# A change to a kernel

A Trainium2 kernel in raw Bass. Each change is traced through the code before it is run; then its result is given, and at the end why.

## The inputs

From the reference program:

~~~python
kernel_name = 'mk_perceiver_d1_seqx_r4_3e5853'
~~~

The reference program's inputs, by name, type and shape:

~~~text
x: float32 [16, 64, 256]
ctx_1024: float32 [16, 256, 256]
mask_BxS2_bk0: bool [16, 256]
L0_xattn_Wq: float32 [256, 256]
L0_xattn_Wkv: float32 [256, 512]
L0_xattn_Wproj: float32 [256, 256]
L0_xattn_bproj: float32 [256]
L0_attn_norm_w: float32 [256]
L0_attn_norm_b: float32 [256]
L0_attn_in_proj_w: float32 [1024, 256]
L0_attn_conv_w: float32 [512, 1, 4]
L0_attn_conv_b: float32 [512]
L0_attn_x_proj_w: float32 [33, 512]
L0_attn_dt_w: float32 [512, 1]
L0_attn_dt_b: float32 [512]
L0_attn_A_log: float32 [512, 16]
L0_attn_D_skip: float32 [512]
L0_attn_out_proj_w: float32 [256, 512]
L0_ffn_w_gate: float32 [1024, 256]
L0_ffn_w_up: float32 [1024, 256]
L0_ffn_w_down: float32 [256, 1024]
~~~

## The kernel

This version passes the check below. Parts that the changes do not touch are left out, as marked.

~~~python
from contextlib import ExitStack
import concourse.bass as bass
from concourse import mybir
ALU = mybir.AluOpType
ACT = mybir.ActivationFunctionType
AX = mybir.AxisListType.X
F32 = mybir.dt.float32
BF16 = mybir.dt.bfloat16
U8 = mybir.dt.uint8
P = 128
B, L, D = 16, 64, 256
LK = 256
H, HD = 16, 16
KD = D // P
NT = B * L // P
TK = 2 * LK
UNITS = 8
DI, DS, DC = 512, 16, 4
NC = DI // P
TG = 512
NG = B * L // TG
SG = TG // L
FI = 1024
NFI = FI // P
EPS = 1e-5
HUGE = 3.4028234663852886e38
QSCALE = HD ** -0.5
MAGIC = 12582912.0
VEC_CONVW, VEC_CONVB, VEC_DTW, VEC_DTB, VEC_D, VEC_ALOG, VEC_NW, VEC_NB = 0, 16, 20, 24, 28, 32, 96, 98
# ... lines 30 to 34 left out
NH, GT = 2, TG // P
HN = DS // NH
HU = 2 * HN * L
NHU = NG * NC * NH * GT
NSLOT = NG * NC * NH
RING_H, RING_X = 4, 5
LAG_ACC = 3
PE, ACTE, DVE, POOL, SP = "tensor", "scalar", "vector", "pool", "sync"
# ... lines 43 to 51 left out
class Tile:
    def __init__(self, i, c):
        self.i, self.c, self.par = i, c, c % 2
        self.t = i * 2 + c
        self.half = i + c // 2
    def step(self, n):
        return Tile(self.i, self.c + n)
def build(nc, x, ctx_t, mask, wq, wkv, wproj, bproj, vecs, cons, win, wall, wout, wg, wu, wd, out):
    with ExitStack() as ctx:
        def sb(name, shape, dt=F32):
            return ctx.enter_context(nc.sbuf_tensor(name, shape, dt))
        from_one = {e: [] for e in (PE, ACTE, DVE, POOL, SP)}
        def sem(name, by=None):
            s = ctx.enter_context(nc.semaphore(name))
            if by is not None:
                from_one[by].append(s)
            return s
# ... lines 69 to 71 left out
        identb = sb("identb", [P, P], BF16)
        eps = sb("eps", [P, 1])
        neg_half = sb("neg_half", [P, 1])
        resid = sb("resid", [P, NT, D])
# ... lines 76 to 103 left out
        wgq = sb("wgq", [P, KD, FI], BF16)
        wuq = sb("wuq", [P, KD, FI], BF16)
        wdq = sb("wdq", [P, NFI, D], BF16)
        wsum = sb("wsum", [P, 3])
        wmean = sb("wmean", [P, 3])
        winv = sb("winv", [P, 3])
        both = sb("both", [P, 26624])
# ... lines 111 to 120 left out
        wkv_sb = first_use(22528, 1024).rearrange("p (k n) -> p k n", k=KD)
        wq_sb = first_use(23552, 512).rearrange("p (k n) -> p k n", k=KD)
        mask_sb = first_use(24064, 1024).bitcast(U8)
        xn1 = first_use(25088, 256)
        xn1t = first_use(25344, 256).rearrange("p (k t) -> p k t", k=KD)
        wproj_sb = first_use(25600, 512).rearrange("p (k n) -> p k n", k=KD)
# ... lines 127 to 130 left out
        h_sb = both[:, 20480:24576].rearrange("p (k n) -> p k n", k=RING_H)
        ut = both[:, 24576:26624].rearrange("p (i s d) -> p i s d", i=2, s=SG)
        f_h = [u_sb[:, k, 0:D] for k in range(2)]
        f_hi = [u_sb[:, k, D:2 * D] for k in range(2)]
# ... lines 135 to 149 stand in the diff
        def bank(k, n=1):
            return ps[:, 512 * k:512 * (k + n)]
        o_ps = bank(4)
        o_view = o_ps.rearrange("p (g r q) -> p g r q", g=4, r=2)
# ... lines 154 to 161 left out
        ln_stats = [sem(f"ln_stats{n}", DVE) for n in range(3)]
        ln_mv = [sem(f"ln_mv{n}", DVE) for n in range(3)]
        ln_ve = [sem(f"ln_ve{n}", POOL) for n in range(3)]
        ln_rstd = [sem(f"ln_rstd{n}", POOL) for n in range(3)]
        ln_out = [sem(f"ln_out{n}", DVE) for n in range(3)]
        xb_ready = sem("xb_ready", POOL)
        x1t_ready, x1t_sb = sem("x1t_ready", PE), sem("x1t_sb", ACTE)
        q_ready, q2_ready = sem("q_ready", PE), sem("q2_ready", DVE)
        k_ready = [sem("k_ready0", PE), sem("k_ready1", PE)]
        k_sb = [sem("k_sb0", ACTE), sem("k_sb1", DVE)]
        v_ready = [sem("v_ready0", PE), sem("v_ready1", PE)]
        v_in_sb = [sem("v_in_sb0", ACTE), sem("v_in_sb1", DVE)]
        maskf_ready = sem("maskf_ready", DVE)
        s_ready = sem("s_ready", PE)
        masked = sem("masked", DVE)
        expd = sem("expd", ACTE)
        rden_ready = sem("rden_ready", DVE)
        normed = sem("normed", POOL)
        pt_ready = sem("pt_ready", PE)
        pt_in_sb = [sem("pt_in_sb0", ACTE), sem("pt_in_sb1", DVE)]
        pv_done = sem("pv_done", PE)
        o_even_ready, att_ready = sem("o_even_ready", DVE), sem("att_ready", DVE)
        proj_ready, y1_ready = sem("proj_ready", PE), sem("y1_ready", DVE)
        resid_ready = sem("resid_ready", POOL)
        x3t_ready, xnt_ready = sem("x3t_ready", PE), sem("xnt_ready", ACTE)
        w_abs, w_sum, w_mean = sem("w_abs", ACTE), sem("w_sum"), sem("w_mean")
        w_inv, w_step = sem("w_inv"), sem("w_step")
        a_exp, a_ready = sem("a_exp"), sem("a_ready")
        inproj_ready, z_sb = sem("inproj_ready", PE), sem("z_sb", ACTE)
        conv_step, xc_ready = sem("conv_step", DVE), sem("xc_ready", ACTE)
        z_silu = sem("z_silu", ACTE)
        pr_ready, bsb_ready = sem("pr_ready", PE), sem("bsb_ready", ACTE)
        bounced, dt_loaded, delta_ready = sem("bounced"), sem("dt_loaded"), sem("delta_ready", ACTE)
        bt_ready, bt_sb, bd_ready = sem("bt_ready", PE), sem("bt_sb", DVE), sem("bd_ready", POOL)
        u_ready, ut_ready = sem("u_ready", POOL), sem("ut_ready", PE)
        ut_dve, ut_act = sem("ut_dve", DVE), sem("ut_act", ACTE)
        c_loaded = [sem(f"c_loaded{n}") for n in range(NH * GT)]
        da_zero, da_ready = sem("da_zero", POOL), sem("da_ready", ACTE)
        db_ready, h_ready = sem("db_ready", PE), sem("h_ready", DVE)
# ... lines 201 to 211 stand in the diff
        N_FIRST, N_LOADED, N_LOADED2 = 16 * 3, 16 * 5, 16 * 3
        N_CONSTS, N_LATE_CONSTS = 4, 4 + 1 + NC
        def count(n):
            return (max(n, 0) if isinstance(n, int) else n) + 1
        def start(eng, name):
            for s in from_one[name]:
                eng.sem_inc(s, 1)
        def lagged(tile, u, lag, first, fn, only=None):
            v = u - lag
            if v >= UNITS or v < 0 and first:
                return
            if only is None or v % UNITS in only:
                fn(tile if v >= 0 else tile.step(-1), v % UNITS)
        def over_tiles(eng, body):
            body(Tile(0, 0), True, False, None)
            for i in range((NT - 4) // 2):
                body(Tile(i, 1), False, False, None)
                body(Tile(i, 2), False, False, None)
            body(Tile(0, NT - 3), False, False, "sum")
            body(Tile(0, NT - 2), False, False, "round")
            body(Tile(0, NT - 1), False, True, None)
        class Half:
            def __init__(self, hu):
                self.hu, self.g, self.idx = hu, hu // (NC * NH * GT), hu // (NH * GT)
                self.c, self.nh, self.tt = self.idx % NC, hu // GT % NH, hu % GT
                self.slot = hu // GT
# ... lines 238 to 310 stand in the diff
            start(sp, SP)
            sp.dma_start(wkv_sb[:], wkv.rearrange("(k p) n -> p k n", p=P)).then_inc(loaded_kv, 16)
            def load_ctx(tile):
                sp.wait_ge(v_ready[1], count(tile.t - 1))
                sp.dma_start(ctx_sb[:, tile.par], ctx_t[bass.ds(tile.t, 1)].rearrange("a p k n -> (a p) k n")
                             ).then_inc(ctx_loaded[tile.par], 16)
            load_ctx(Tile(0, 0))
            sp.dma_start(mask_sb[:], mask).then_inc(loaded_mask, 16)
            sp.dma_start(resid[:, 1:], x[P:].rearrange("(t p) d -> p t d", p=P)).then_inc(loaded, 16)
            sp.dma_start(vec[:], vecs).then_inc(loaded, 16)
            load_ctx(Tile(0, 1))
# ... lines 322 to 324 left out
            for n, w in enumerate((wg, wu, wd)):
# ... lines 326 to 333 left out
            for g in range(NG):
# ... lines 335 to 337 left out
                sp.wait_ge(delta_ready, count(g * NC))
# ... lines 339 to 361 left out
        def _(pe):
            start(pe, PE)
            def scores(tile, u):
# ... lines 365 to 370 left out
                for bb in range(2):
                    for v in (u, u + 1):
                        rows = slice(32 * (v % 4), 32 * (v % 4) + 32)
                        mm = pe.matmul(bank(v % 2)[:, bb * LK:(bb + 1) * LK],
# ... lines 375 to 378 left out
            def turn_probs(tile, u):
                pe.wait_ge(normed, count(tile.t * 16 + (2 * u + 2)))
                pe.wait_ge(pt_in_sb[u % 2], count(tile.t * 4 + u // 2))
                for q in range(2):
                    for kt in range(2):
                        tr = pe.transpose(bank(2 + u % 2)[:, (q * 2 + kt) * P:(q * 2 + kt + 1) * P],
                                          sm[:, u, q * LK + kt * P:q * LK + (kt + 1) * P], ident)
                tr.then_inc(pt_ready, 1)
            def values(tile, u):
# ... lines 388 to 394 left out
                for bb in range(2):
                    for kt in range(2):
                        for j in range(4):
                            mm = pe.matmul(o_ps[32 * j:32 * j + 32, (hf * 2 + bb) * P:(hf * 2 + bb + 1) * P],
# ... lines 399 to 401 left out
            def keys(tile, hf):
# ... lines 403 to 407 left out
                for k in range(KD):
                    mm = pe.matmul(bank(6 - hf), wkv_sb[:, k, hf * P:(hf + 1) * P], ctx_sb[:, tile.par, k],
                                   start=k == 0, stop=k == KD - 1)
                mm.then_inc(k_ready[hf], 1)
            def queries_in(tile):
                pe.wait_ge(ln_out[0], count(tile.t + 1))
                pe.wait_ge(xnt_ready, count(tile.t * 2 - 4))
                for k in range(KD):
                    tr = pe.transpose(bank(7)[:, k * P:(k + 1) * P], xn1[:, k * P:(k + 1) * P], ident)
                tr.then_inc(x1t_ready, 1)
            def queries(tile):
                pe.wait_ge(x1t_sb, count(tile.t + 1))
                pe.wait_ge(k_sb[0], count(tile.t + 1))
                for hf in range(KD):
                    for k in range(KD):
                        mm = pe.matmul(bank(6)[:, hf * P:(hf + 1) * P], wq_sb[:, k, hf * P:(hf + 1) * P],
                                       xn1t[:, k], start=k == 0, stop=k == KD - 1)
                mm.then_inc(q_ready, 1)
            def vals(tile, bb):
# ... lines 427 to 430 left out
                for kt in range(2):
                    for k in range(KD):
                        mm = pe.matmul(bank(5 + bb)[:, kt * D:(kt + 1) * D],
# ... lines 434 to 522 left out
            def x_proj(g, c, k, free):
                pe.wait_ge(free[0], count(free[1]))
                pe.wait_ge(xc_ready, count(g * NC + c + 1))
                mm = pe.matmul(bank(k), wall_sb[:, c], xc[:, ring_x(g, c)], start=c == 0, stop=c == NC - 1)
                if c == NC - 1:
                    mm.then_inc(pr_ready, 1)
            def turn_b(g, k, free):
# ... lines 530 to 532 left out
                for s in range(SG):
                    for r in range(2):
                        out_v = bank(k)[L * r:L * (r + 1), 0:GT * DS].rearrange("p (t h s n) -> p t h s n", t=GT, h=NH, s=2)
                        mm = pe.matmul(out_v[:, s // 2, :, s % 2], bsb[:, s * L:(s + 1) * L], rows[:, :, r],
                                       start=True, stop=True)
                mm.then_inc(bt_ready, 1)
            def turn_u(i, half, k, free):
                pe.wait_ge(free[0], count(free[1]))
                pe.wait_ge(u_ready, count(i + 1))
                for s in range(4):
                    at = (half * 4 + s) * L
                    for r in range(2):
                        mm = pe.matmul(bank(k)[L * r:L * (r + 1), s * P:(s + 1) * P],
                                       u_sb[:, i % 2, at:at + L], ident, start=True, stop=True)
                mm.then_inc(ut_ready, 1)
            def seed(i):
# ... lines 549 to 556 left out
                for tt in range(GT):
                    mm = pe.matmul(bank(4 + i % 2)[:, tt * P:(tt + 1) * P],
# ... lines 559 to 561 left out
            def inflow(hu):
# ... lines 563 to 568 left out
                if e.idx in (2, 3):
                    pe.wait_ge(ut_act, count((e.idx - 2) * 2 + e.tt // 2 + 1))
                else:
                    pe.wait_ge(ut_dve, count((e.idx if e.idx < 2 else e.idx - 2) * 2 + e.tt // 2 + 1))
                pe.wait_ge(bd_ready, count(e.g * NH * GT + e.block + 1))
                for s in range(2):
                    for r in range(2):
                        out_v = bank(2 * (hu % 2) + r).rearrange("p (n s t) -> p n s t", s=2, t=L)
                        mm = pe.matmul(out_v[:, :, s], ut[L * r:L * (r + 1), e.idx % 2, 2 * e.tt + s],
                                       bd[L * r:L * (r + 1), e.nh, e.tt, s * HN // 2 * L:(s + 1) * HN // 2 * L],
                                       start=True, stop=True, skip_group_check=True)
                mm.then_inc(db_ready, 1)
            def accumulate(hu):
                e = Half(hu)
                pe.wait_ge(g_ready, count(hu + 1))
                for n in range(HN):
                    mm = pe.matmul(bank(4 + e.idx % 2)[:, e.tt * P:(e.tt + 1) * P], h_sb[:, hu % RING_H, n * P:(n + 1) * P], ident, start=False,
                                   stop=e.nh == NH - 1 and n == HN - 1, is_transpose=True, skip_group_check=True)
                mm.then_inc(y_acc, 1)
            def turn_gated(g, tt, k, free):
                pe.wait_ge(free[0], count(free[1]))
                pe.wait_ge(yz_ready, count(g * NC + NC))
                for c in range(NC):
                    tr = pe.transpose(bank(k)[:, c * P:(c + 1) * P], zst[:, g, tt, c * P:(c + 1) * P], ident)
                tr.then_inc(yzt_ready, 1)
            def out_proj(g, half, k, free):
                pe.wait_ge(free[0], count(free[1]))
                for tt in (2 * half, 2 * half + 1):
                    pe.wait_ge(yz_sb, count(g * GT + tt + 1))
                    for c in range(NC):
# ... lines 599 to 604 stand in the diff
            project(t7, False)
            turn_b(0, 3, (pt_in_sb[1], NT * 4))
            turn_u(0, 0, 6, (z_sb, NC))
# ... lines 608 to 610 left out
            for hu in range(NHU):
                inflow(hu)
                if hu >= LAG_ACC:
                    accumulate(hu - LAG_ACC)
                if hu == 4:
                    turn_u(1, 0, 6, (ut_dve, 1))
                if hu == 5:
                    turn_u(1, 1, 7, (ut_dve, 2))
                if hu == 7:
                    pe.wait_ge(ut_dve, count(3))
# ... lines 621 to 655 left out
                if hu == 40:
                    turn_u(6, 0, 7, (ut_dve, 7))
                    turn_u(6, 1, 6, (ut_dve, 8))
                if hu == 43:
                    turn_gated(0, 0, 7, (ut_dve, 9))
                    turn_gated(0, 1, 6, (ut_dve, 10))
                if hu == 44:
                    out_proj(0, 0, 7, (yz_sb, 1))
                if hu == 45:
                    turn_gated(0, 2, 6, (yz_sb, 2))
                if hu == 46:
                    turn_gated(0, 3, 7, (x2_ready, 2))
                if hu == 47:
                    out_proj(0, 1, 6, (yz_sb, 3))
                if hu == 49:
                    turn_u(7, 0, 7, (yz_sb, 4))
                if hu == 50:
# ... lines 673 to 681 stand in the diff
            act.dma_start(con[:], cons).then_inc(loaded_first, 16)
            act.dma_start(resid[:, 0], x[0:P]).then_inc(loaded_first, 16)
            act.dma_start(wq_sb[:], wq.rearrange("(k p) n -> p k n", p=P)).then_inc(loaded_first, 16)
            def copy_keys(tile):
                act.wait_ge(k_ready[0], count(tile.t + 1))
                act.wait_ge(s_ready, count(tile.t * 8 - 8))
                act.activation(kt_sb[:, tile.par, 0], bank(6), ACT.Copy).then_inc(k_sb[0], 1)
            def copy_vals(tile):
                act.wait_ge(v_ready[0], count(tile.t + 1))
                act.wait_ge(pv_done, count(tile.t * 2 - 2))
                act.activation(v_sb[:, tile.par, 0].rearrange("p k d -> p (k d)"), bank(5), ACT.Copy
                               ).then_inc(v_in_sb[0], 1)
            def copy_x1t(tile):
                act.wait_ge(x1t_ready, count(tile.t + 1))
                act.wait_ge(q_ready, count(tile.t))
                act.activation(xn1t[:].rearrange("p k t -> p (k t)"), bank(7)[:, 0:D], ACT.Copy).then_inc(x1t_sb, 1)
            def exps(tile, u):
                act.wait_ge(masked, count(tile.t * 16 + (2 * u + 2)))
                act.wait_ge(rden_ready, count(tile.t * 8 + (u - 7)))
                for q in range(2):
                    s = sm[:, u, q * LK:(q + 1) * LK]
                    act.activation(s, s, ACT.Exp, scale=-1.0, bias=negmax[:, u, q:q + 1],
                                   accum_out=den[:, u, q:q + 1]).then_inc(expd, 1)
# ... lines 705 to 709 left out
            def copy_xnt(tile, b=7):
                act.wait_ge(x3t_ready, count(tile.t + 1))
                for k in range(KD):
                    act.activation(xnt[:, k, bass.ds(tile.t * P, P)], bank(b)[:, k * P:(k + 1) * P], ACT.Identity,
                                   scale=vec[:, VEC_NW + k:VEC_NW + k + 1], bias=vec[:, VEC_NB + k:VEC_NB + k + 1]
                                   ).then_inc(xnt_ready, 1)
            def body(tile, first, last, weights):
                nxt, prev = tile.step(1), tile.step(-1)
# ... lines 718 to 757 left out
            def silu_gates(g):
                act.wait_ge(z_sb, count(g * NC + NC))
                gates = zst[:, g].rearrange("p t d -> p (t d)")
# ... lines 761 to 766 left out
            def softplus(g):
                act.wait_ge(dt_loaded, 16 * (g + 1))
                act.wait_ge(u_ready, count(g * NC))
                for c in range(NC):
                    act.activation(delta[:, ring_x(g, c)], dtb[:], ACT.Softplus,
                                   scale=vec[:, VEC_DTW + c:VEC_DTW + c + 1],
                                   bias=vec[:, VEC_DTB + c:VEC_DTB + c + 1]).then_inc(delta_ready, 1)
# ... lines 774 to 793 left out
            def copy_yz(g, tt, k):
                act.wait_ge(yzt_ready, count(g * GT + tt + 1))
                if g == 0 and tt < 2:
                    act.wait_ge(bt_ready, count(NG))
                    act.wait_ge(bounced, 16 * NG)
                    act.wait_ge(proj_ready, count(NT))
                else:
                    act.wait_ge(outproj_ready, count(g * GT + tt - 1))
                act.activation(yz[:, tt % 2], bank(k), ACT.Copy).then_inc(yz_sb, 1)
# ... lines 803 to 847 left out
            copy_yz(0, 0, 7)
            copy_yz(0, 1, 6)
            copy_yz(0, 2, 6)
# ... lines 851 to 879 stand in the diff
            dve.memset(ones[:], 1.0).then_inc(consts, 1)
            dve.memset(eps[:], EPS).then_inc(consts, 1)
            dve.memset(neg_half[:], -0.5).then_inc(consts, 1)
            dve.memset(bank(4), 0.0).then_inc(consts, 1)
            dve.wait_ge(loaded_first, N_FIRST)
            def ln_first(n, tile, src, src_sem, src_val):
                if src_sem is not None:
                    dve.wait_ge(src_sem, count(src_val))
                dve.wait_ge(ln_mv[n], count(tile.t))
                dve.bn_stats(stats[n][:], src).then_inc(ln_stats[n], 1)
# ... lines 890 to 897 left out
            def x_of(tile):
                return resid[:, bass.ds(tile.t, 1)].rearrange("p a d -> p (a d)")
# ... lines 900 to 902 left out
            def copy_keys(tile):
                dve.wait_ge(k_ready[1], count(tile.t + 1))
                dve.wait_ge(s_ready, count(tile.t * 8 - 8))
                dve.tensor_copy(kt_sb[:, tile.par, 1], bank(5)).then_inc(k_sb[1], 1)
# ... lines 907 to 961 left out
            def body(tile, first, last, weights):
                nxt, prev = tile.step(1), tile.step(-1)
# ... lines 964 to 1059 left out
            def scan(hu):
                e = Half(hu)
                if hu == 0:
                    dve.wait_ge(v_ready[1], count(NT))
                    dve.wait_ge(q_ready, count(NT))
                    dve.wait_ge(w_step, 9)
                dve.wait_ge(db_ready, count(hu + 1))
                dve.wait_ge(da_ready, count(HN * (e.slot + 1)))
                dve.wait_ge(y_acc, count(hu - RING_H + 1))
                dve.tensor_tensor_scan(h_sb[:, hu % RING_H], da[e.slot % 2][:, e.tt * HU:(e.tt + 1) * HU],
                                       bank(2 * (hu % 2), 2), 0.0, ALU.mult, ALU.add).then_inc(h_ready, 1)
            def gate(i):
                g, c = i // NC, i % NC
                dve.wait_ge(y_acc, count(NH * GT * (i + 1)))
                dve.wait_ge(z_silu, count(g + 1))
                gates = zst[:, g, :, c * P:(c + 1) * P]
                dve.tensor_tensor(gates, bank(4 + i % 2).rearrange("p (t d) -> p t d", t=GT), gates, ALU.mult
                                  ).then_inc(yz_ready, 1)
# ... lines 1078 to 1082 left out
            def copy_ut(i, half, k):
                dve.wait_ge(ut_ready, count(2 * i + half + 1))
                dve.wait_ge(db_ready, count(NH * GT * (i - 1)))
                dve.tensor_copy(ut[:, i % 2, half * 4:half * 4 + 4].rearrange("p s d -> p (s d)"), bank(k)
                                ).then_inc(ut_dve, 1)
            def add_scan(g, half):
                dve.wait_ge(resid_ready, count(NT))
# ... lines 1090 to 1158 stand in the diff
            dve.wait_ge(v_ready[1], count(NT))
            dve.wait_ge(q_ready, count(NT))
            dve.wait_ge(proj_ready, count(NT))
            copy_b(0, 3)
            copy_ut(0, 0, 6)
            copy_ut(0, 1, 7)
            for hu in range(NHU):
# ... lines 1166 to 1172 left out
                if hu in (9, 10, 13, 14):
                    c = (9, 10, 13, 14).index(hu)
# ... lines 1175 to 1188 left out
                if hu == 44:
                    add_scan(0, 0)
                if hu == 47:
                    add_scan(0, 1)
                if hu == 49:
# ... lines 1194 to 1216 stand in the diff
            def rstds(n, tile):
                pool.wait_ge(ln_mv[n], count(tile.t + 1))
                pool.tensor_tensor(vareps[n][:], meanvar[n][:, 1:2], eps[:], ALU.add).then_inc(ln_ve[n], 1)
                pool.wait_ge(ln_ve[n], count(tile.t + 1))
                pool.wait_ge(ln_out[n], count(tile.t))
                pool.tensor_tensor(rstd[n][:], vareps[n][:], neg_half[:], ALU.pow).then_inc(ln_rstd[n], 1)
            def x_of(tile):
                return resid[:, bass.ds(tile.t, 1)].rearrange("p a d -> p (a d)")
            def add_bias(tile):
                pool.wait_ge(ln_out[0], count(tile.t + 1))
                pool.tensor_tensor(x_of(tile), x_of(tile), bproj_sb[:], ALU.add).then_inc(xb_ready, 1)
            def normalise(tile, u):
                pool.wait_ge(rden_ready, count(tile.t * 8 + (u + 1)))
                pool.sem_inc(passed, 1)
                for q in range(2):
                    s = sm[:, u, q * LK:(q + 1) * LK]
                    pool.tensor_scalar(s, s, rden[:, u, q:q + 1], 1.0, ALU.mult, ALU.mult).then_inc(normed, 1)
            def body(tile, first, last, weights):
                nxt, prev = tile.step(1), tile.step(-1)
# ... lines 1236 to 1246 left out
            def pool_resid(tile):
                pool.wait_ge(ln_out[1], count(tile.t + 1))
                pool.tensor_tensor(x_of(tile), y1[:], z[:], ALU.add).then_inc(resid_ready, 1)
# ... lines 1250 to 1257 left out
            def spread_b(g, nh, tt):
                pool.wait_ge(bt_sb, count(g + 1))
                if g:
                    pool.wait_ge(db_ready, count((NC - 1) * NH * GT + nh * GT + tt + 1))
                pool.tensor_tensor(
                    bd[:, nh, tt].rearrange("p (n t) -> p n t", n=HN),
                    con[:, CON_M64:CON_M64 + L].unsqueeze(1).broadcast_to([P, HN, L]),
                    bt[:, tt, nh].unsqueeze(2).broadcast_to([P, HN, L]),
                    ALU.mult).then_inc(bd_ready, 1)
            def weigh(hu):
                e = Half(hu)
                pool.wait_ge(h_ready, count(hu + 1))
                pool.wait_ge(c_loaded[e.block], 16 * (e.g + 1))
                h = h_sb[:, hu % RING_H]
                pool.tensor_tensor(h, h, cb[:, e.nh, e.tt], ALU.mult).then_inc(g_ready, 1)
            def u_of(g, c):
                pool.wait_ge(delta_ready, count(g * NC + c + 1))
                pool.wait_ge(xc_ready, count(g * NC + c + 1))
# ... lines 1276 to 1287 stand in the diff
            for k in range(2):
                pool.memset(da[k].rearrange("p (s t) -> p s t", t=L)[:, :, 0:1], 0.0).then_inc(da_zero, 1)
            spread_b(0, 0, 0)
            rstds(1, t7)
            u_of(0, 0)
            spread_b(0, 0, 1)
            for hu in range(NHU):
# ... lines 1295 to 1299 left out
                    pool_resid(t7)
                if hu in (2, 5, 7):
                    u_of(0, (2, 5, 7).index(hu) + 1)
                if hu in (23, 24, 36, 39):
# ... lines 1304 to 1316 stand in the diff
    from concourse.bass_utils import run_bass_kernel_spmd
    a = {k: np.asarray(v) for k, v in inputs.items()}
    def per_partition(v):
        v = v.reshape(v.shape[0] // P, P, *v.shape[1:])
# ... lines 1321 to 1362 left out
~~~

## The check

Each version is built for the chip and then run in the instruction-level simulator with its race detector on. The run must end, and the outputs must be finite and agree with the reference within bounds. A version can fail by a data race, a semaphore race, a deadlock, NaN or inf, wrong values, a read of memory that it has not written, or a refusal by the build. The simulator fills memory that was never written with NaN and refuses most reads of bytes that still belong to an earlier tile.

## Change 1, to the kernel above

~~~diff
--- before.py
+++ after.py
@@ -135,15 +135,16 @@
         f_hqb = [dtb[:, P * k:P * (k + 1)].bitcast(BF16) for k in range(2)]
         f_hqtb = [dtb[:, P * (2 + k):P * (3 + k)].bitcast(BF16).rearrange("p (k t) -> p k t", k=KD)
                   for k in range(2)]
-        f_s = [sb(f"f_s{k}", [P, 16]) for k in range(2)]
+        f_s = [sb(f"f_s{t}", [P, 16]) for t in range(NT)]
         f_sg = [xc[:, 2 * k:2 * k + 2].rearrange("p a t -> p (a t)") for k in range(2)]
         f_gu = [zst[:, 0, 2 * k:2 * k + 2].rearrange("p a t -> p (a t)") for k in range(2)]
         f_gi = [delta[:, 2 * k:2 * k + 2].rearrange("p a t -> p (a t)") for k in range(2)]
         f_gqb = [bd[:, 0, k].bitcast(BF16) for k in range(2)]
         f_gqtb = [bd[:, 1, k].bitcast(BF16).rearrange("p (k t) -> p k t", k=NFI) for k in range(2)]
         f_o = [y1, z]
-        (C_ST, C_MV, C_VE, C_RS, C_M, C_CL, C_INV, C_SG, C_SU, C_M2) = (0, 6, 8, 9, 10, 11, 12, 13, 14, 15)
-        f_s2 = [sb(f"f_s2{k}", [P, 4]) for k in range(2)]
+        (C_ST, C_MV, C_VE, C_RS, C_M, C_CL, C_INV, C_SG, C_SU) = (0, 6, 8, 9, 10, 11, 12, 13, 14)
+        f_s2 = [sb(f"f_s2{t}", [P, 7]) for t in range(NT)]
+        C_MAX, C_MIN, C_M2, C_CL2, C_INV2, C_A, C_OUT = range(7)
         wq3 = [w[:].rearrange("p k n -> p (k n)") for w in (wgq, wuq, wdq)]
         wscratch = delta[:, 0:4].rearrange("p c t -> p (c t)")
         ps = ctx.enter_context(nc.psum_tensor("ps", [P, 8 * 512], F32))
@@ -201,11 +202,15 @@
         g_ready, y_seed, y_acc = sem("g_ready", POOL), sem("y_seed", PE), sem("y_acc", PE)
         yz_ready, yzt_ready, yz_sb = sem("yz_ready", DVE), sem("yzt_ready", PE), sem("yz_sb", ACTE)
         outproj_ready, x2_ready = sem("outproj_ready", PE), sem("x2_ready", DVE)
-        f_st, f_gu_ready = sem("f_st", DVE), sem("f_gu_ready", DVE)
-        f_dve, f_pool, f_hq = sem("f_dve", DVE), sem("f_pool", POOL), sem("f_hq", DVE)
+        f_st, f_ve, f_rs = sem("f_st", DVE), sem("f_ve", POOL), sem("f_rs", POOL)
+        f_xn, f_max, f_cl = sem("f_xn", POOL), sem("f_max", DVE), sem("f_cl", DVE)
+        f_inv, f_sgs = sem("f_inv", DVE), sem("f_sgs", DVE)
+        f_hi_ready, f_hq = sem("f_hi_ready", POOL), sem("f_hq", POOL)
         f_hqt, f_hqt_sb = sem("f_hqt", PE), sem("f_hqt_sb", ACTE)
         f_gate, f_up, f_silu = sem("f_gate", PE), sem("f_up", PE), sem("f_silu", ACTE)
-        f_dve2 = sem("f_dve2", DVE)
+        f_min2, f_max2 = sem("f_min2", DVE), sem("f_max2", DVE)
+        f_gu_ready, f_cl2, f_inv2 = sem("f_gu_ready", DVE), sem("f_cl2", DVE), sem("f_inv2", DVE)
+        f_a, f_os, f_gi_ready = sem("f_a", DVE), sem("f_os", DVE), sem("f_gi_ready", ACTE)
         f_gq, f_gqt, f_gqt_sb = sem("f_gq", DVE), sem("f_gqt", PE), sem("f_gqt_sb", ACTE)
         f_down, f_out = sem("f_down", PE), sem("f_out", DVE)
         stored = [sem("stored0", SP), sem("stored1", SP)]
@@ -238,73 +243,8 @@
                 self.block = self.nh * GT + self.tt
         def ring_x(g, c):
             return (g * NC + c) % RING_X
-        def over_ffn(eng, step, then=None):
-            step(Tile(0, 0), False, True, True)
-            if then is not None:
-                then()
-            for i in range((NT - 4) // 2):
-                step(Tile(i, 1), True, True, True)
-                step(Tile(i, 2), True, True, True)
-            step(Tile(0, NT - 3), True, True, True)
-            step(Tile(0, NT - 2), True, True, False)
-            step(Tile(0, NT - 1), True, False, False)
-        N_FD1, N_FD2 = 6, 5
-        def ffn_pe(pe, turn_gated, out_proj):
-            tb = bank(6).bitcast(BF16)
-            tb2 = bank(7).bitcast(BF16)
-            def inputs(tile, first=False):
-                k = tile.par
-                if first:
-                    pe.wait_ge(x2_ready, count(NT // NG))
-                pe.wait_ge(f_hq, count(tile.t + 1))
-                pe.wait_ge(f_hqt_sb, count(tile.t))
-                for j in range(KD):
-                    tr = pe.transpose(tb[:, j * P:(j + 1) * P], f_hqb[k][:, j * P:(j + 1) * P], identb[:])
-                tr.then_inc(f_hqt, 1)
-                pe.wait_ge(f_hqt_sb, count(tile.t + 1))
-                pe.wait_ge(f_silu, count(tile.t))
-                if first:
-                    pe.wait_ge(yz_ready, count(NG * NC))
-                for n in range(2):
-                    for j in range(KD):
-                        mm = pe.matmul(bank(4 + n), f_hqtb[k][:, j], wgq[:, j, n * 512:(n + 1) * 512],
-                                       start=j == 0, stop=j == KD - 1)
-                mm.then_inc(f_gate, 1)
-                pe.wait_ge(f_gu_ready, count(tile.t))
-                if first:
-                    pe.wait_ge(h_ready, count(NHU))
-                for n in range(2):
-                    for j in range(KD):
-                        mm = pe.matmul(bank(n), f_hqtb[k][:, j], wuq[:, j, n * 512:(n + 1) * 512],
-                                       start=j == 0, stop=j == KD - 1)
-                mm.then_inc(f_up, 1)
-            def activations(tile):
-                k = tile.par
-                pe.wait_ge(f_gq, count(tile.t + 1))
-                pe.wait_ge(f_gqt_sb, count(tile.t))
-                for j in range(NFI):
-                    tr = pe.transpose(tb2[:, j * P:(j + 1) * P], f_gqb[k][:, j * P:(j + 1) * P], identb[:])
-                tr.then_inc(f_gqt, 1)
-                pe.wait_ge(f_gqt_sb, count(tile.t + 1))
-                pe.wait_ge(f_out, count(tile.t - 1))
-                for j in range(NFI):
-                    mm = pe.matmul(bank(2 + k)[:, 0:D], f_gqtb[k][:, j], wdq[:, j], start=j == 0, stop=j == NFI - 1)
-                mm.then_inc(f_down, 1)
-            def step(tile, before, nxt, after):
-                if nxt:
-                    inputs(tile.step(1))
-                activations(tile)
-            pe.wait_ge(w_step, 9)
-            inputs(Tile(0, 0), True)
-            g = NG - 1
-            turn_gated(g, 0, 6, (f_hqt_sb, 1))
-            turn_gated(g, 1, 7, (yz_sb, g * GT))
-            out_proj(g, 0, 6, (yz_sb, g * GT + 1))
-            turn_gated(g, 2, 7, (yz_sb, g * GT + 2))
-            turn_gated(g, 3, 6, (x2_ready, g * GT + 2))
-            out_proj(g, 1, 7, (yz_sb, g * GT + 3))
-            pe.wait_ge(x2_ready, count(NT))
-            over_ffn(pe, step)
+        f_turn = [bank(4)[:, P * k:P * (k + 1)].bitcast(BF16) for k in range(2)]
+        f_down_ps = bank(4)[:, D:2 * D]
         block = ctx.enter_context(nc.Block())
         @block.sync
         def _(sp):
@@ -599,6 +539,49 @@
                         mm = pe.matmul(bank(k)[:, tt % 2 * D:(tt % 2 + 1) * D], yz[:, tt % 2, c * P:(c + 1) * P],
                                        wout_sb[:, c], start=c == 0, stop=c == NC - 1)
                     mm.then_inc(outproj_ready, 1)
+            def turn_input(t):
+                pe.wait_ge(f_hq, count(t + 1))
+                if t == 0:
+                    pe.wait_ge(yz_ready, count(NG * NC - 1))
+                pe.wait_ge(f_hqt_sb, count(t - 1))
+                for j in range(KD):
+                    tr = pe.transpose(f_turn[t % 2][:, j * P:(j + 1) * P], f_hqb[t % 2][:, j * P:(j + 1) * P], identb[:])
+                tr.then_inc(f_hqt, 1)
+            def gates(t):
+                if t == 0:
+                    pe.wait_ge(ut_dve, count(2 * (NG * NC - 2)))
+                pe.wait_ge(f_hqt_sb, count(t + 1))
+                pe.wait_ge(f_silu, count(t))
+                for n in range(2):
+                    for j in range(KD):
+                        mm = pe.matmul(bank(6 + n), f_hqtb[t % 2][:, j], wgq[:, j, n * 512:(n + 1) * 512],
+                                       start=j == 0, stop=j == KD - 1)
+                mm.then_inc(f_gate, 1)
+            def up(t):
+                if t == 0:
+                    pe.wait_ge(h_ready, count(NHU - 1))
+                pe.wait_ge(f_gu_ready, count(t))
+                for n in range(2):
+                    for j in range(KD):
+                        mm = pe.matmul(bank(n), f_hqtb[t % 2][:, j], wuq[:, j, n * 512:(n + 1) * 512],
+                                       start=j == 0, stop=j == KD - 1)
+                mm.then_inc(f_up, 1)
+            def activations(t):
+                if t == 0:
+                    pe.wait_ge(yz_ready, count(NG * NC))
+                pe.wait_ge(f_gq, count(t + 1))
+                pe.wait_ge(f_gqt_sb, count(t))
+                for j in range(NFI):
+                    tr = pe.transpose(bank(5).bitcast(BF16)[:, j * P:(j + 1) * P], f_gqb[t % 2][:, j * P:(j + 1) * P],
+                                      identb[:])
+                tr.then_inc(f_gqt, 1)
+            def down(t):
+                pe.wait_ge(f_gqt_sb, count(t + 1))
+                pe.wait_ge(f_out, count(t))
+                for j in range(NFI):
+                    mm = pe.matmul(f_down_ps, f_gqtb[t % 2][:, j], wdq[:, j], start=j == 0, stop=j == NFI - 1)
+                mm.then_inc(f_down, 1)
+            pe.wait_ge(w_step, 9)
             for c in range(NC):
                 x_proj(0, c, 5, (z_sb, NC - 1))
             pe.wait_ge(xnt_ready, count(NT * 2 - 2))
@@ -673,9 +656,41 @@
                     turn_u(7, 1, 6, (x2_ready, 4))
                 if hu % (NH * GT) == 5 and NH * GT <= hu < NHU - NH * GT:
                     seed(hu // (NH * GT) + 1)
-            for hu in range(NHU - LAG_ACC, NHU):
-                accumulate(hu)
-            ffn_pe(pe, turn_gated, out_proj)
+                if hu == NHU - 3:
+                    turn_input(0)
+                if hu == NHU - 2:
+                    gates(0)
+            accumulate(NHU - 3)
+            up(0)
+            turn_input(1)
+            accumulate(NHU - 2)
+            gates(1)
+            accumulate(NHU - 1)
+            up(1)
+            turn_gated(1, 0, 2, (h_ready, NHU))
+            activations(0)
+            turn_gated(1, 1, 2, (yz_sb, GT + 1))
+            turn_input(2)
+            out_proj(1, 0, 3, (h_ready, NHU))
+            down(0)
+            gates(2)
+            up(2)
+            turn_gated(1, 2, 2, (yz_sb, GT + 2))
+            activations(1)
+            turn_gated(1, 3, 2, (yz_sb, GT + 3))
+            turn_input(3)
+            out_proj(1, 1, 3, (x2_ready, GT + 2))
+            down(1)
+            gates(3)
+            for t in range(2, NT):
+                if t + 1 < NT:
+                    up(t + 1)
+                activations(t)
+                if t + 2 < NT:
+                    turn_input(t + 2)
+                down(t)
+                if t + 2 < NT:
+                    gates(t + 2)
         @block.scalar
         def _(act):
             start(act, ACTE)
@@ -851,29 +866,43 @@
             copy_yz(0, 3, 7)
             for sl in range(12, NSLOT):
                 slot(sl)
-            def inputs(tile):
-                k = tile.par
-                act.wait_ge(f_hqt, count(tile.t + 1))
-                act.wait_ge(f_up, count(tile.t - 1))
-                act.activation(f_hqtb[k].rearrange("p k t -> p (k t)"), bank(6).bitcast(BF16)[:, 0:D], ACT.Copy
+            def copy_input(t):
+                act.wait_ge(f_hqt, count(t + 1))
+                act.wait_ge(f_up, count(t - 1))
+                act.activation(f_hqtb[t % 2].rearrange("p k t -> p (k t)"), f_turn[t % 2], ACT.Copy
                                ).then_inc(f_hqt_sb, 1)
-                act.wait_ge(f_gate, count(tile.t + 1))
-                act.wait_ge(f_gu_ready, count(tile.t - 1))
-                act.activation(f_sg[k], bank(4, 2), ACT.Silu, scale=f_s[k][:, C_SG:C_SG + 1]).then_inc(f_silu, 1)
-            def step(tile, before, nxt, after):
-                if nxt:
-                    inputs(tile.step(1))
-                act.wait_ge(f_gqt, count(tile.t + 1))
-                act.wait_ge(f_down, count(tile.t - 1))
-                act.activation(f_gqtb[tile.par].rearrange("p k t -> p (k t)"), bank(7).bitcast(BF16)[:, 0:FI],
-                               ACT.Copy).then_inc(f_gqt_sb, 1)
+            def silu_gate(t):
+                act.wait_ge(f_gate, count(t + 1))
+                act.wait_ge(f_sgs, count(t + 1))
+                act.wait_ge(f_gu_ready, count(t - 1))
+                act.activation(f_sg[t % 2], bank(6, 2), ACT.Silu, scale=f_s[t][:, C_SG:C_SG + 1]).then_inc(f_silu, 1)
+            def round_inner(t):
+                act.wait_ge(f_a, count(t + 1))
+                act.wait_ge(f_gq, count(t - 1))
+                act.activation(f_gi[t % 2], f_gu[t % 2], ACT.Copy, scale=f_s2[t][:, C_A:C_A + 1], bias=MAGIC
+                               ).then_inc(f_gi_ready, 1)
+            def copy_inner(t):
+                act.wait_ge(f_gqt, count(t + 1))
+                act.wait_ge(f_down, count(t - 1))
+                act.activation(f_gqtb[t % 2].rearrange("p k t -> p (k t)"), bank(5).bitcast(BF16)[:, 0:FI], ACT.Copy
+                               ).then_inc(f_gqt_sb, 1)
             act.wait_ge(y_seed, count(NG * NC))
             act.wait_ge(u_ready, count(NG * NC))
+            copy_input(0)
+            silu_gate(0)
+            copy_input(1)
+            silu_gate(1)
             act.wait_ge(db_ready, count(NHU))
-            inputs(Tile(0, 0))
-            for tt, k in enumerate((6, 7, 7, 6)):
-                copy_yz(1, tt, k)
-            over_ffn(act, step)
+            for t in range(NT):
+                round_inner(t)
+                if t < 2:
+                    copy_yz(1, 2 * t, 2)
+                copy_inner(t)
+                if t < 2:
+                    copy_yz(1, 2 * t + 1, 2)
+                if t + 2 < NT:
+                    copy_input(t + 2)
+                    silu_gate(t + 2)
         @block.vector
         def _(dve):
             start(dve, DVE)
@@ -1090,69 +1119,63 @@
                 for tt in (2 * half, 2 * half + 1):
                     r = resid[:, g * GT + tt]
                     dve.wait_ge(outproj_ready, count(g * GT + 2 * half + 2))
-                    dve.tensor_tensor(r, bank((6 if half else 7) if g == 0 else (7 if half else 6))
+                    dve.tensor_tensor(r, bank((6 if half else 7) if g == 0 else 3)
                                       [:, tt % 2 * D:(tt % 2 + 1) * D], r, ALU.add).then_inc(x2_ready, 1)
-            def ffn_statistics(tile):
-                s = f_s[tile.par]
-                dve.wait_ge(f_dve, count(tile.t * N_FD1 - N_FD1))
-                dve.bn_stats(s[:, C_ST:C_ST + 6], x_of(tile)).then_inc(f_st, 1)
-                dve.wait_ge(f_st, count(tile.t * 2 + 1))
+            def input_row(t):
+                return resid[:, t]
+            def ffn_statistics(t):
+                s = f_s[t]
+                dve.wait_ge(x2_ready, count(t + 1))
+                dve.bn_stats(s[:, C_ST:C_ST + 6], input_row(t)).then_inc(f_st, 1)
+                dve.wait_ge(f_st, count(t * 2 + 1))
                 dve.sem_inc(passed, 1)
                 dve.bn_aggr(s[:, C_MV:C_MV + 2], s[:, C_ST:C_ST + 6]).then_inc(f_st, 1)
-            def inputs(tile):
-                k, s = tile.par, f_s[tile.par]
+            def input_scale(t):
+                s = f_s[t]
                 def col(c, n=1):
                     return s[:, c:c + n]
-                def done(j):
-                    return tile.t * N_FD1 + j
-                dve.wait_ge(f_pool, count(tile.t * 2 + 2))
-                dve.tensor_scalar(f_h[k], x_of(tile), col(C_MV), col(C_RS), ALU.subtract, ALU.mult).then_inc(f_dve, 1)
-                dve.wait_ge(f_dve, count(done(1)))
-                dve.tensor_reduce(col(C_M), f_h[k], AX, ALU.max, apply_absolute_value=True).then_inc(f_dve, 1)
-                dve.wait_ge(f_dve, count(done(2)))
-                dve.tensor_scalar(col(C_CL), col(C_M), EPS, 1.0 / 127.0, ALU.max, ALU.mult).then_inc(f_dve, 1)
-                dve.wait_ge(f_dve, count(done(3)))
-                dve.reciprocal(col(C_INV), col(C_CL)).then_inc(f_dve, 1)
-                dve.wait_ge(f_silu, count(tile.t - 1))
-                dve.tensor_scalar(col(C_SG, 2), wmean[:, 0:2], col(C_CL), None, ALU.mult).then_inc(f_dve, 1)
-                dve.wait_ge(f_dve, count(done(5)))
-                dve.tensor_scalar(f_hi[k], f_h[k], col(C_INV), MAGIC, ALU.mult, ALU.add).then_inc(f_dve, 1)
-                dve.wait_ge(f_dve, count(done(6)))
-                dve.wait_ge(f_hqt, count(tile.t - 1))
-                dve.tensor_scalar(f_hqb[k], f_hi[k], MAGIC, 127.0, ALU.subtract, ALU.min).then_inc(f_hq, 1)
-            def output(tile):
-                k = tile.par
-                dve.wait_ge(f_down, count(tile.t + 1))
-                dve.wait_ge(stored[k], count(tile.half * 16))
-                dve.scalar_tensor_tensor(f_o[k][:], bank(2 + k)[:, 0:D], f_s2[k][:, 3:4], x_of(tile), ALU.mult, ALU.add
-                                         ).then_inc(f_out, 1)
-            def step(tile, before, nxt, after):
-                k, s, s2 = tile.par, f_s[tile.par], f_s2[tile.par]
-                def done(j):
-                    return tile.t * N_FD2 + j
-                if nxt:
-                    inputs(tile.step(1))
-                dve.wait_ge(f_silu, count(tile.t + 1))
-                dve.wait_ge(f_up, count(tile.t + 1))
-                dve.scalar_tensor_tensor(f_gu[k], bank(0, 2), s[:, C_SU:C_SU + 1], f_sg[k], ALU.mult, ALU.mult
-                                         ).then_inc(f_gu_ready, 1)
-                if before:
-                    output(tile.step(-1))
-                dve.wait_ge(f_gu_ready, count(tile.t + 1))
-                dve.tensor_reduce(s2[:, 0:1], f_gu[k], AX, ALU.max, apply_absolute_value=True).then_inc(f_dve2, 1)
-                if after:
-                    ffn_statistics(tile.step(2))
-                dve.wait_ge(f_dve2, count(done(1)))
-                dve.tensor_scalar(s2[:, 1:2], s2[:, 0:1], EPS, 1.0 / 127.0, ALU.max, ALU.mult).then_inc(f_dve2, 1)
-                dve.wait_ge(f_dve2, count(done(2)))
-                dve.reciprocal(s2[:, 2:3], s2[:, 1:2]).then_inc(f_dve2, 1)
-                dve.wait_ge(f_out, count(tile.t - 1))
-                dve.tensor_tensor(s2[:, 3:4], s2[:, 1:2], wmean[:, 2:3], ALU.mult).then_inc(f_dve2, 1)
-                dve.wait_ge(f_dve2, count(done(4)))
-                dve.tensor_scalar(f_gi[k], f_gu[k], s2[:, 2:3], MAGIC, ALU.mult, ALU.add).then_inc(f_dve2, 1)
-                dve.wait_ge(f_dve2, count(done(5)))
-                dve.wait_ge(f_gqt, count(tile.t - 1))
-                dve.tensor_scalar(f_gqb[k], f_gi[k], MAGIC, 127.0, ALU.subtract, ALU.min).then_inc(f_gq, 1)
+                dve.wait_ge(f_xn, count(t + 1))
+                dve.tensor_reduce(col(C_M), f_h[t % 2], AX, ALU.max, apply_absolute_value=True).then_inc(f_max, 1)
+                dve.wait_ge(f_max, count(t + 1))
+                dve.tensor_scalar(col(C_CL), col(C_M), EPS, 1.0 / 127.0, ALU.max, ALU.mult).then_inc(f_cl, 1)
+                dve.wait_ge(f_cl, count(t + 1))
+                dve.reciprocal(col(C_INV), col(C_CL)).then_inc(f_inv, 1)
+                dve.tensor_scalar(col(C_SG, 2), wmean[:, 0:2], col(C_CL), None, ALU.mult).then_inc(f_sgs, 1)
+            def product(t):
+                dve.wait_ge(f_silu, count(t + 1))
+                dve.wait_ge(f_up, count(t + 1))
+                dve.wait_ge(f_gi_ready, count(t - 1))
+                dve.tensor_tensor_reduce(f_gu[t % 2], bank(0, 2), f_sg[t % 2], 1.0, -HUGE, ALU.mult, ALU.max,
+                                         f_s2[t][:, C_MAX:C_MAX + 1]).then_inc(f_gu_ready, 1)
+                dve.wait_ge(f_gu_ready, count(t + 1))
+                dve.tensor_scalar(f_gi[t % 2], f_gu[t % 2], 1.0, HUGE, ALU.mult, ALU.min,
+                                  accum_out=f_s2[t][:, C_MIN:C_MIN + 1]).then_inc(f_min2, 1)
+                dve.wait_ge(f_min2, count(t + 1))
+                dve.scalar_tensor_tensor(f_s2[t][:, C_M2:C_M2 + 1], f_s2[t][:, C_MIN:C_MIN + 1], -1.0,
+                                         f_s2[t][:, C_MAX:C_MAX + 1], ALU.mult, ALU.max).then_inc(f_max2, 1)
+            def inner_scale(t):
+                s2, up_scale = f_s2[t], f_s[t][:, C_SU:C_SU + 1]
+                def col(c):
+                    return s2[:, c:c + 1]
+                dve.wait_ge(f_max2, count(t + 1))
+                dve.wait_ge(f_sgs, count(t + 1))
+                dve.tensor_scalar(col(C_CL2), col(C_M2), up_scale, EPS, ALU.mult, ALU.max).then_inc(f_cl2, 1)
+                dve.wait_ge(f_cl2, count(t + 1))
+                dve.reciprocal(col(C_INV2), col(C_CL2)).then_inc(f_inv2, 1)
+                dve.wait_ge(f_inv2, count(t + 1))
+                dve.tensor_scalar(col(C_A), col(C_INV2), up_scale, 127.0, ALU.mult, ALU.mult).then_inc(f_a, 1)
+                dve.tensor_scalar(col(C_OUT), col(C_CL2), wmean[:, 2:3], 1.0 / 127.0, ALU.mult, ALU.mult
+                                  ).then_inc(f_os, 1)
+            def inner_to_bf16(t):
+                dve.wait_ge(f_gi_ready, count(t + 1))
+                dve.wait_ge(f_gqt, count(t - 1))
+                dve.tensor_scalar(f_gqb[t % 2], f_gi[t % 2], MAGIC, 127.0, ALU.subtract, ALU.min).then_inc(f_gq, 1)
+            def output(t):
+                dve.wait_ge(f_down, count(t + 1))
+                dve.wait_ge(f_os, count(t + 1))
+                dve.wait_ge(stored[t % 2], count(t // 2 * 16))
+                dve.scalar_tensor_tensor(f_o[t % 2][:], f_down_ps, f_s2[t][:, C_OUT:C_OUT + 1], input_row(t),
+                                         ALU.mult, ALU.add).then_inc(f_out, 1)
             pick_heads(t7)
             add_proj(t7)
             dve.wait_ge(pv_done, count(NT * 2))
@@ -1194,23 +1217,27 @@
                     copy_ut(7, 0, 7)
                 if hu == 50:
                     copy_ut(7, 1, 6)
-                if hu == 51:
-                    dve.wait_ge(x2_ready, count(NT // NG))
-                    ffn_statistics(Tile(0, 0))
-                    ffn_statistics(Tile(0, 1))
-            def finish_scan():
-                add_scan(NG - 1, 0)
-                add_scan(NG - 1, 1)
-                dve.wait_ge(x2_ready, count(NT))
-            dve.wait_ge(ut_ready, count(2 * NG * NC))
-            inputs(Tile(0, 0))
-            gate(NG * NC - 1)
+                if hu in (51, 55, 60):
+                    ffn_statistics((51, 55, 60).index(hu))
+                if hu in (54, 58):
+                    input_scale((54, 58).index(hu))
             dve.wait_ge(yzt_ready, count(GT))
-            dve.wait_ge(yz_ready, count(NG * NC))
-            dve.wait_ge(db_ready, count(NHU))
-            dve.wait_ge(da_ready, count(HN * NSLOT))
-            over_ffn(dve, step, finish_scan)
-            output(Tile(0, NT - 1))
+            for t in range(NT):
+                product(t)
+                inner_scale(t)
+                if t + 2 < NT:
+                    input_scale(t + 2)
+                if t == 0:
+                    gate(NG * NC - 1)
+                    dve.wait_ge(db_ready, count(NHU))
+                else:
+                    output(t - 1)
+                inner_to_bf16(t)
+                if t in (1, 3):
+                    add_scan(NG - 1, t // 2)
+                if t + 3 < NT:
+                    ffn_statistics(t + 3)
+            output(NT - 1)
         @block.gpsimd
         def _(pool):
             start(pool, POOL)
@@ -1276,12 +1303,28 @@
                 pool.wait_ge(ut_ready, count(2 * (g * NC + c - 1)))
                 pool.tensor_tensor(u_sb[:, c % 2], delta[:, ring_x(g, c)], xc[:, ring_x(g, c)], ALU.mult
                                    ).then_inc(u_ready, 1)
-            def ffn_rstd(tile):
-                s = f_s[tile.par]
-                pool.wait_ge(f_st, count(tile.t * 2 + 2))
-                pool.tensor_tensor(s[:, C_VE:C_VE + 1], s[:, C_MV + 1:C_MV + 2], eps[:], ALU.add).then_inc(f_pool, 1)
-                pool.wait_ge(f_pool, count(tile.t * 2 + 1))
-                pool.tensor_tensor(s[:, C_RS:C_RS + 1], s[:, C_VE:C_VE + 1], neg_half[:], ALU.pow).then_inc(f_pool, 1)
+            def normal_input(t):
+                s = f_s[t]
+                pool.wait_ge(f_st, count(t * 2 + 2))
+                pool.tensor_tensor(s[:, C_VE:C_VE + 1], s[:, C_MV + 1:C_MV + 2], eps[:], ALU.add).then_inc(f_ve, 1)
+                pool.wait_ge(f_ve, count(t + 1))
+                pool.tensor_tensor(s[:, C_RS:C_RS + 1], s[:, C_VE:C_VE + 1], neg_half[:], ALU.pow).then_inc(f_rs, 1)
+                if t == 0:
+                    pool.wait_ge(ut_ready, count(2 * NG * NC))
+                pool.wait_ge(f_rs, count(t + 1))
+                pool.wait_ge(f_hi_ready, count(t - 1))
+                pool.tensor_scalar(f_h[t % 2], resid[:, t], s[:, C_MV:C_MV + 1], s[:, C_RS:C_RS + 1], ALU.subtract,
+                                   ALU.mult).then_inc(f_xn, 1)
+            def round_input(t):
+                pool.wait_ge(f_inv, count(t + 1))
+                pool.wait_ge(f_hq, count(t - 1))
+                pool.tensor_scalar(f_hi[t % 2], f_h[t % 2], f_s[t][:, C_INV:C_INV + 1], MAGIC, ALU.mult, ALU.add
+                                   ).then_inc(f_hi_ready, 1)
+                if t == 0:
+                    pool.wait_ge(delta_ready, count(NG * NC))
+                pool.wait_ge(f_hi_ready, count(t + 1))
+                pool.wait_ge(f_hqt, count(t - 1))
+                pool.tensor_scalar(f_hqb[t % 2], f_hi[t % 2], MAGIC, 127.0, ALU.subtract, ALU.min).then_inc(f_hq, 1)
             pool.wait_ge(s_ready, count(NT * 8))
             pool.wait_ge(pt_ready, count(NT * 8))
             pool.wait_ge(w_step, 9)
@@ -1304,13 +1347,13 @@
                     u_of(1, (23, 24, 36, 39).index(hu))
                 if 27 <= hu < 27 + NH * GT:
                     spread_b(1, (hu - 27) // GT, (hu - 27) % GT)
-                if hu == 52:
-                    ffn_rstd(Tile(0, 0))
-                    ffn_rstd(Tile(0, 1))
-            def step(tile, before, nxt, after):
-                if after:
-                    ffn_rstd(tile.step(2))
-            over_ffn(pool, step)
+                if hu in (52, 56):
+                    normal_input((52, 56).index(hu))
+                if hu in (55, 59):
+                    round_input((55, 59).index(hu))
+            for t in range(2, NT):
+                normal_input(t)
+                round_input(t)
 def kernel(**inputs):
     import numpy as np
     import concourse.bacc as bacc
~~~

### Trace

1. Hunks in order.
- @135: `f_s`, `f_s2` become one tensor per tile; new column names.
- @201: `f_dve`, `f_pool`, `f_dve2` are replaced by one semaphore per step.
- @238: `over_ffn`, `ffn_pe` go; `f_turn` (bank 4, columns 0:256) and `f_down_ps` (bank 4, columns 256:512) come.
- @599: PE gains `turn_input` (bank 4), `gates` (6, 7), `up` (0, 1), `activations` (5), `down` (4).
- @673: new PE order; g=1 `turn_gated` uses bank 2, `out_proj` bank 3.
- @851: ACT gains `copy_input`, `silu_gate`, `round_inner`, `copy_inner`.
- @1090: DVE gains `input_scale`, `product`, `inner_scale`, `inner_to_bf16`, `output`; `add_scan(1, ·)` reads bank 3.
- @1194: new DVE order.
- @1276, @1304: Pool gains `normal_input`, `round_input`.

2. Constants. NT=8, NG=2, NC=4, GT=4, NHU=64, and `idx = hu // 8`. `count(n)` means n increments have landed. `accumulate(hu)` writes `bank(4 + idx % 2)`, so idx 6 (hu 48–55) uses bank 4 and idx 7 uses bank 5. The added SBUF is under 1 KiB per partition.

3. First use of the banks.
- Bank 4: `turn_input(0)` waits `yz_ready` count(7), so gate(6), the last scan reader of bank 4, is done.
- Banks 6, 7: `gates(0)` waits `ut_dve` count(12). Of 16 turns, 4 go through `ut_act` (idx 2, 3), leaving 12, so this is the last `copy_ut`.
- Banks 0, 1: `up(0)` waits `h_ready` count(63), which covers scan(62); scan(63) reads banks 2, 3.
- Banks 2, 3: `turn_gated(1,0,2)` and `out_proj(1,0,3)` wait `h_ready` 64.
- Bank 5: `activations(0)` waits `yz_ready` count(8), after gate(7).
All five first uses are covered.

4. Can the tail deadlock? Pool at hu 52 runs `normal_input(0)`, which needs `f_st` 2 (DVE hu 51) and `ut_ready` 16 (PE hu 50). DVE hu 54 needs `f_xn` 1 and Pool hu 55 needs `f_inv` 1. PE hu 61 needs `f_hq` 1. Each producer comes earlier. After its loop DVE runs product(0), needing `up(0)`, which follows accumulate(61) and weigh(61). input_scale(2) needs `normal_input(2)`, which follows weigh(63) and `f_st` 6 from hu 60. gate(7) needs `y_acc` 64, and PE reaches accumulate(63) after gates(1), which needs only `f_hqt_sb` 2 and `f_silu` 1. `ffn_statistics(4)` at t=1 needs `x2_ready` 5 and follows `add_scan(1,0)`, whose `out_proj(1,0)` precedes `down(0)` on PE. output(0) needs down(0), reachable once copy_yz(1,1) is done. `add_scan(1,1)` at t=3 precedes `ffn_statistics(6)`. No cycle turns up.

5. Bank 4 now has three users: PE, ACT (`copy_input`) and DVE (`output`). The Trainium skill, "PSUM — Partial Sum Buffer", states that two engines on one bank and quadrant at once collide, even at disjoint columns and even read against read. All accesses span 128 partitions. Is each pair ordered?
- `turn_input(1)` against `copy_input(0)`: its own wait is `f_hqt_sb` count(0), but gates(0) earlier waited `f_hqt_sb` count(1). In general gates(t+1) precedes turn_input(t+2), which closes this pair.
- `turn_input(t+2)` against `output(t-1)`: activations(t) waits `f_gq` count(t+1), raised by inner_to_bf16(t), which DVE issues after output(t-1). This is an indirect link only.
- `down(0)` against `copy_input(2)`: PE runs turn_input(2), `out_proj(1,0,3)`, down(0). ACT runs copy_yz(1,0), copy_inner(0), copy_yz(1,1), copy_input(2). `out_proj` waits `yz_sb` 6 from copy_yz(1,1). copy_input(2) waits `f_hqt` 3 and `f_up` 1, both met by then. down(0) waits `f_gqt_sb` 1 and `f_out` count(0), neither of which involves `f_hqt_sb` 3. So ACT reads `f_turn[0]` while PE may be writing `f_down_ps`.

6. Middle trip, t=3. PE runs activations(3), turn_input(5), down(3). ACT runs copy_inner(3), then copy_input(5). copy_inner(3) raises `f_gqt_sb` to 4, which releases down(3), eight accumulating matmuls into bank 4. The very next ACT instruction is copy_input(5), whose waits `f_hqt` 6 and `f_up` 4 are met once turn_input(5) ends, before down(3) begins. Both start on the same event, so the overlap is the natural schedule. After down(3), output(3) reads bank 4 with waits `f_down`, `f_os` and `stored`, none tied to `f_hqt_sb` 6 either. The pair recurs for t=0 to 5; at t=6 and 7 there is no copy_input. In the removed code the input transposes went to bank 6 and the down result to `bank(2 + k)`, so this sharing is new.

7. `f_gi` has a new writer. product(t) uses `f_gi[t % 2]` as the dummy output of the min pass, and `round_inner(t)` on ACT writes it again.
- product(t) against round_inner(t-2): `dve.wait_ge(f_gi_ready, count(t - 1))` closes it.
- round_inner(t) after the dummy write: `f_a` follows the chain `f_min2`, `f_max2`, `f_cl2`, `f_inv2`, so it is ordered.
- product(t) against the read of `f_gi` by inner_to_bf16(t-2): both are on DVE and product has no `f_gq` wait. product(t) waits `f_up` count(t+1), and for t≥2 up(t) follows activations(t-2) on PE, which waited `f_gq` count(t-1). This closes through PE.

8. Aliased SBUF.
- `f_h` and `f_hi` sit in `u_sb`, guarded by `ut_ready` count(16) in `normal_input(0)`. For t≥2, `f_hi_ready` count(t-1) covers round_input(t-2), which itself waited `f_inv`, after the reduce that read `f_h`.
- `f_hqb` sits in `dtb`, guarded by `delta_ready` count(8). `f_hqtb` follows through `f_hq` and `f_hqt`.
- `f_gqb` and `f_gqtb` sit in `bd`; DVE and ACT both wait `db_ready` count(64).
- `f_gu` sits in `zst[:, 0]`, and `yzt_ready` count(4) precedes product(0).
- `f_gi` in `delta`: the removed `da_ready` count(HN·NSLOT) wait is covered by scan(63), which waits `da_ready` count(8·16).
- `f_sg` in `xc`: ACT waits `y_seed` and `u_ready` first.
None of these is left open.

9. Operands. The Pool instructions touch SBUF only. `tensor_tensor_reduce` has one PSUM input. The bf16 transposes start on 4-byte boundaries with even runs. `round_inner` passes the immediate `bias=MAGIC` to `ACT.Copy`; the Trainium skill, "ScalarE: Activation LUTs", allows immediate scale and bias. A transpose clears bank 4's written-bits, but PE finishes turn_input(t+2) before down(t) opens with `start=j == 0`, so the sum is intact.

10. Values. C_SU>0 scales `f_gu`, so `max(C_M2·C_SU, EPS)` is the old clamp and C_A = 127·C_SU/clamp. C_OUT = clamp·wmean/127 matches the old output scale. The arithmetic agrees with the removed form.

11. Weighing. No deadlock, operand fault or value error shows in the printed lines. The remaining fault is bank 4: `down(t)` writes it while `copy_input(t+2)` reads it, with no semaphore between them, first at down(0) against copy_input(2). From t=2 on both are released by the same copy_inner. The bytes are disjoint, so only a bank-level check sees it. The forecast is a PSUM bank conflict, reported as a data race.

Verdict before the run: it fails with a data race (chance of passing: 20 in 100).

### Result

The version failed with a data race.

~~~text
PsumBankConflict: PSUM bank conflict (core 0): PE WRITE(ps) and the earlier Activation READ(ps) both use PSUM bank 4, partitions 0-31, and nothing orders them: the earlier instruction is Activation instruction #381 and engine PE is only synchronized with Activation instructions through #380.
Prior Instruction I-3827 : ACT Activation wait:S[f_up]>=2 out=[dt.bfloat16@dtb_set+512:[[1024, 128], [1, 256]]] in=[dt.bfloat16@ps_set+4096:[[8192, 128], [1, 256]], 0, 1, 0] func=ActivationFunctionType.Copy  update:S[f_hqt_sb]++1
Current Instruction I-2804 :  PE Matmult wait:S[f_out]>=1 out=[dt.float32@ps_set+2304:[[4096, 128], [1, 256]]] in=[dt.bfloat16@wdq_set:[[2048, 128], [1, 256]], dt.bfloat16@both_set+36864:[[53248, 128], [1, 128]]] start_tensor_calc=True stop_tensor_calc=False tile_size=(128, 128) tile_position=(0, 0) 
~~~

## Trying a fix

Steps 5 and 11 found it. PE's `ps_set+2304` is `f_down_ps` and `f_out` at 1 is `down(0)`; Activation's `ps_set+4096` is `f_turn[0]` and `f_up` at 2 is `copy_input(2)`. PE must wait for that copy's `f_hqt_sb` before `down(t)`, since every bank has users.

~~~diff
--- before.py
+++ after.py
@@ -577,4 +577,5 @@
                 tr.then_inc(f_gqt, 1)
             def down(t):
+                pe.wait_ge(f_hqt_sb, count(min(t + 3, NT)))
                 pe.wait_ge(f_gqt_sb, count(t + 1))
                 pe.wait_ge(f_out, count(t))
~~~

The wait puts `copy_input(t+2)` before `down(t)`, and so before `output(t)`, which also reads bank 4. `turn_input(t+2)` precedes `down(t)` on PE, `up(t)` precedes both, and `copy_yz(1, 1)` needs nothing later, so no deadlock appears. The next increment of `f_hqt_sb` follows `turn_input(t+3)`, after the wait. The run stopped at the first conflict, so a later race or a wrong value may still show; that is the main risk. Chance of passing: 85 in 100.

The patched version passed the check.

The run confirms that the wait on `f_hqt_sb` in `down(t)` ends the conflict and that no later fault shows in the simulator; the patched version was not run on a chip. It cures the fault and gives up only the overlap of `down(t)` with `copy_input(t+2)`. The cause's "must wait" is too strong: moving `f_down_ps` to bank 2 or 3, with the g=1 uses there ordered against it, is another possible cure.

## Why change 1 failed

The deciding rule comes from the Trainium skill, "PSUM — Partial Sum Buffer": two engines on one bank and quadrant need an order even when their columns are disjoint. Before the change the two accesses were in different banks, `bank(6)` for the input transposes and `bank(2 + k)` for the down result.

A chip could be harmed: that page reports `PSUM_COLLISION` and mostly wrong reads when two such accesses overlap in time.

The trace in hindsight. Step 5 decided it by naming the pair and the missing wait; step 6 carried it to the later trips.

Step 6's second pair, `output(t)` against `copy_input(t+2)`, is closed by the same patch: `output(t)` waits for `f_down` from `down(t)`, which now follows the copy. Step 5's indirect link from `output(t-1)` to `turn_input(t+2)` is unchanged in the patched version, which passed, as did the operands of step 9 and the arithmetic of step 10.

Step 3's count of 12 `ut_dve` copies, step 4's order of the left-out producers and step 8's guards rest partly on left-out lines. The pass supports them without testing each alone.

To carry over. When a change packs two PSUM regions into one bank and quadrant at different columns, list every engine that touches either region and find a semaphore, or a chain of them, that orders each cross-engine pair in the new issue order; disjoint columns do not separate them.
